# A change to a kernel

A Trainium2 kernel in raw Bass. Each change is traced through the code before it is run; then its result is given, and at the end why.

## The kernel

This version passes the check below. Parts that the changes do not touch are left out, as marked.

~~~python
import concourse.bass as bass
from concourse import mybir
from contextlib import ExitStack
F32 = mybir.dt.float32
BF16 = mybir.dt.bfloat16
ALU = mybir.AluOpType
ACT = mybir.ActivationFunctionType
AX_X = mybir.AxisListType.X
EPS = 1e-5
ROUND = 1.5 * 2.0 ** 23
QMAX = 127.0
def started(value):
    return not isinstance(value, int) or value > 0
# ... lines 14 to 17 left out
def attention_block(nc, x, ctx, g_xattn, wq, wk, wv, wo, gq, gk, x1):
    B, SQ, DM = x.shape
    _, SK, DC = ctx.shape
    D = gq.shape[0]
    INNER = wq.shape[1]
    H = INNER // D
    P = 128
    PAIRS = B // 2
    QT = 2 * SQ
    G = 4
    NG = H // G
    UNITS = 2 * NG
    CM = DM // P
    CC = DC // P
    KVT = -(-SK // P)
    KV = [min(P, SK - t * P) for t in range(KVT)]
    SKP = SK + SK % 2
    NT = DM // P
    ctx_rows = ctx.rearrange("b s d -> (b s) d")
    x_rows = x.rearrange("b s d -> (b s) d")
    def shared_uses(prefetch):
# ... lines 39 to 53 stand in the diff
                  + [("q", NG, h) for h in range(G)] + [("qss", NG)])
    AT_FIRST = {k: n for n, k in enumerate(first_uses)}
# ... lines 56 to 59 left out
    def use(i, key):
        if isinstance(i, int) and i < 0:
            return AT_FIRST[key], AT_FIRST[key] % 2
# ... lines 63 to 68 stand in the diff
        def sem(name):
            return stack.enter_context(nc.semaphore(name))
        wk_hi, wk_lo = sb("wk_hi", [P, CC, INNER], BF16), sb("wk_lo", [P, CC, INNER], BF16)
        wq_hi, wq_lo = sb("wq_hi", [P, CM, INNER], BF16), sb("wq_lo", [P, CM, INNER], BF16)
        wv_hi, wv_lo = sb("wv_hi", [P, CC, INNER], BF16), sb("wv_lo", [P, CC, INNER], BF16)
        wo_hi, wo_lo = sb("wo_hi", [P, H, DM], BF16), sb("wo_lo", [P, H, DM], BF16)
        work = sb("work", [P, 2 * INNER], F32)
        stage = work[:, :].rearrange("p (s n) -> p s n", s=2)
        khat = work[:, 0:2 * KVT * G * D].rearrange("p (u t n) -> p u t n", u=2, t=KVT)
        ksq = work[:, 2 * KVT * G * D:2 * KVT * G * D + 2 * G * D].rearrange("p (s n) -> p s n", s=2)
        assert 2 * KVT * G * D + 2 * G * D <= 2 * INNER
        ctx_raw = sb("ctx_raw", [P, 2, KVT, DC], F32)
        nat_hi, nat_lo = sb("nat_hi", [P, 2, KVT, DC], BF16), sb("nat_lo", [P, 2, KVT, DC], BF16)
        ctxT_hi, ctxT_lo = sb("ctxT_hi", [P, 2, CC, SKP], BF16), sb("ctxT_lo", [P, 2, CC, SKP], BF16)
        xin = sb("xin", [SQ, 2, DM], F32)
        xT_hi, xT_lo = sb("xT_hi", [P, CM, QT], BF16), sb("xT_lo", [P, CM, QT], BF16)
# ... lines 85 to 91 stand in the diff
        yT = sb("yT", [P, NT, QT], F32)
        xres = sb("xres", [SQ, 2, DM], F32)
        ident, ones = sb("ident", [P, P], F32), sb("ones", [P, 2], F32)
        minus_half = sb("minus_half", [P, 8], F32)
        g_row = sb("g_row", [P, 3], F32)
        gqk, gate = sb("gqk", [P, 1], F32), sb("gate", [P, 1], F32)
# ... lines 98 to 104 stand in the diff
            return stack.enter_context(nc.psum_tensor(name, [P, 512], F32))
        keys_ps = [bank(f"keys_ps{n}") for n in range(2)]
        turn_ps = [bank(f"turn_ps{n}") for n in range(2)]
        score_ps = [bank(f"score_ps{n}") for n in range(2)]
# ... lines 109 to 112 left out
        consts_ready, ident_zero, small_in = sem("consts_ready"), sem("ident_zero"), sem("small_in")
# ... lines 114 to 122 left out
        kvar_done, krs_done, khat_done = sem("kvar_done"), sem("krs_done"), sem("khat_done")
        turned, turn_hi, turn_lo = sem("turned"), sem("turn_hi"), sem("turn_lo")
        scored, nmax_done, nbias_done = sem("scored"), sem("nmax_done"), sem("nbias_done")
        exp_done, rden_done, prob_done = sem("exp_done"), sem("rden_done"), sem("prob_done")
        shared_done, shared_free = sem("shared_done"), sem("shared_free")
        ctxT_hi_done, xT_hi_done, u_hi_done = sem("ctxT_hi_done"), sem("xT_hi_done"), sem("u_hi_done")
        q_hi_done, q_sq_done, o_hi_done = sem("q_hi_done"), sem("q_sq_done"), sem("o_hi_done")
        qvar_done, qrs_done = sem("qvar_done"), sem("qrs_done")
# ... lines 131 to 142 left out
        def _(sp):
# ... lines 144 to 156 left out
            def store(i, b):
                sp.wait_ge(shared_free, use(i, ("yt", b))[0] + 1)
# ... lines 159 to 168 left out
            with sp.Fori(0, PAIRS - 1) as i:
                for b in range(2):
                    sp.wait_ge(ctxT_hi_done, (i * 2 + b + 1) * CC)
# ... lines 172 to 180 left out
            for b in range(2):
                store(PAIRS - 1, b)
            for b in range(2):
                sp.wait_ge(x1_out[b], PAIRS * 16)
        @block.tensor
        def _(eng):
            pe = nc.tensor
# ... lines 188 to 194 stand in the diff
                out = keys_ps[(KVT * u + t) % 2][0:KV[t], :]
                for c in range(CC):
                    cols = slice(t * P, t * P + KV[t])
                    last = product(pe, out, ctxT_hi[:, b, c, cols], ctxT_lo[:, b, c, cols],
                                   wk_hi[:, c, hg * 512:(hg + 1) * 512], wk_lo[:, c, hg * 512:(hg + 1) * 512],
# ... lines 200 to 206 stand in the diff
                    eng.wait_ge(turn_lo, n - 1)
                for t in range(KVT):
                    last = pe.transpose(turn_ps[h % 2][:, t * P:t * P + KV[t]],
# ... lines 210 to 217 stand in the diff
                product(pe, score_ps[h % 2][0:SQ, 0:SK], qT_hi[:, h, qs], qT_lo[:, h, qs],
# ... lines 219 to 234 stand in the diff
                for t in range(KVT):
                    cols, rows = slice(c * P, (c + 1) * P), slice(0, KV[t])
                    last = product(pe, shared_ps[k][:, 0:G * SQ], nat_hi[rows, b, t, cols], nat_lo[rows, b, t, cols],
                                   pT_hi[rows, t, :], pT_lo[rows, t, :], t == 0, t == KVT - 1)
                last.then_inc(shared_done, 1)
            def turn_ctx(i, b):
                for c in range(CC):
                    n, k = use(i, ("ctx", b, c))
                    if c == 0:
                        eng.wait_ge(ctx_in[b], (i + 2) * 32)
                    if started(n - 1):
                        eng.wait_ge(shared_free, n - 1)
                    for t in range(KVT):
                        last = pe.transpose(shared_ps[k][:, t * P:t * P + KV[t]],
                                            ctx_raw[0:KV[t], b, t, c * P:(c + 1) * P], ident[0:KV[t], 0:KV[t]])
                    last.then_inc(shared_done, 1)
            def turn_x(i, b):
                n, k = use(i, ("x", b))
                eng.wait_ge(xhat_ready, (i + 1) * 2 + b + 1)
                if started(n - 1):
                    eng.wait_ge(shared_free, n - 1)
                for c in range(CM):
                    last = pe.transpose(shared_ps[k][:, c * SQ:(c + 1) * SQ],
                                        xin[:, b, c * P:(c + 1) * P], ident[0:SQ, 0:SQ])
                last.then_inc(shared_done, 1)
            def queries(i, hg):
                w = hg % NG
                for h in range(G):
                    n, k = use(i, ("q", hg, h))
                    if hg == NG and h == 0:
                        eng.wait_ge(shared_free, use(i, ("x", 1))[0] + 1)
                    if started(n - 1):
                        eng.wait_ge(shared_free, n - 1)
                    cols = slice((w * G + h) * D, (w * G + h + 1) * D)
                    for c in range(CM):
# ... lines 270 to 279 stand in the diff
                                         qsq[:, h, b * SQ:(b + 1) * SQ], ones[:, 0:1], start=True, stop=True)
                last.then_inc(shared_done, 1)
            def heads_out(i, hg):
                for h in range(G):
                    n, k = use(i, ("o", hg, h))
                    if h == 0:
                        eng.wait_ge(shared_free, use(i, ("u", 2 * hg + 1, CC - 1))[0] + 1)
                    if started(n - 1):
                        eng.wait_ge(shared_free, n - 1)
                    cols = slice((hg * G + h) * D, (hg * G + h + 1) * D)
                    for c in range(CC):
                        last = product(pe, shared_ps[k][:, 0:QT], wv_hi[:, c, cols], wv_lo[:, c, cols],
                                       uT_hi[:, c, h, :], uT_lo[:, c, h, :], c == 0, c == CC - 1)
                    last.then_inc(shared_done, 1)
            def project(i):
                for m in range(NT):
                    n, k = use(i, ("y", m))
                    if started(n - 1):
                        eng.wait_ge(shared_free, n - 1)
                    for h in range(H):
                        if m == 0 and h == H - 1:
                            eng.wait_ge(shared_free, use(i, ("o", NG - 1, G - 1))[0] + 1)
                        last = product(pe, shared_ps[k][:, 0:QT], wo_hi[:, h, m * P:(m + 1) * P],
                                       wo_lo[:, h, m * P:(m + 1) * P], oT_hi[:, h, :], oT_lo[:, h, :],
                                       h == 0, h == H - 1)
                    last.then_inc(shared_done, 1)
                for b in range(2):
                    n, k = use(i, ("yt", b))
                    eng.wait_ge(shared_free, use(i, ("y", NT - 1))[0] + 1)
                    if started(n - 1):
                        eng.wait_ge(shared_free, n - 1)
                    for m in range(NT):
                        last = pe.transpose(shared_ps[k][0:SQ, m * P:(m + 1) * P],
                                            yT[:, m, b * SQ:(b + 1) * SQ], ident[:, :])
# ... lines 314 to 354 stand in the diff
        @block.scalar
        def _(eng):
            act = nc.scalar
            def copy(out, in_):
                return act.activation(out, in_, ACT.Copy)
            def square_keys(i, u, t):
                n = i * (UNITS * KVT) + (KVT * u + t)
                k = (KVT * u + t) % 2
# ... lines 363 to 384 stand in the diff
                eng.wait_ge(shared_done, n + 1)
                copy(uT_hi[:, c, :, (u % 2) * SQ:(u % 2 + 1) * SQ],
                     shared_ps[k][:, 0:G * SQ].rearrange("p (h q) -> p h q", h=G)).then_inc(u_hi_done, 1)
            def turn_ctx_hi(i, b):
                for c in range(CC):
                    n, k = use(i, ("ctx", b, c))
                    eng.wait_ge(shared_done, n + 1)
                    copy(ctxT_hi[:, b, c, 0:SK], shared_ps[k][:, 0:SK]).then_inc(ctxT_hi_done, 1)
# ... lines 393 to 397 left out
            def queries_hi(i, hg):
                for h in range(G):
                    n, k = use(i, ("q", hg, h))
                    eng.wait_ge(shared_done, n + 1)
                    act.activation(qsq[:, h, :], shared_ps[k][:, 0:QT], ACT.Square).then_inc(q_sq_done, 1)
                    act.activation(qT_hi[:, h, :], shared_ps[k][:, 0:QT], ACT.Copy,
                                   scale=gqk[:, 0:1]).then_inc(q_hi_done, 1)
            def heads_out_hi(i, hg):
                for h in range(G):
                    n, k = use(i, ("o", hg, h))
                    eng.wait_ge(shared_done, n + 1)
# ... lines 409 to 441 stand in the diff
            for n, (src, hi, lo) in enumerate(pieces):
# ... lines 443 to 454 stand in the diff
        @block.vector
        def _(eng):
# ... lines 457 to 459 left out
            def sum_keys(i, u, t):
                n = i * (UNITS * KVT) + (KVT * u + t)
                k = (KVT * u + t) % 2
                eng.wait_ge(ksq_done, n + 1)
                dve.tensor_reduce(kss[0:KV[t], k, :], ksq[0:KV[t], k, :].rearrange("p (h d) -> p h d", h=G),
                                  AX_X, ALU.add).then_inc(kss_done, 1)
            def scale_keys(i, u, t):
                n = i * (UNITS * KVT) + (KVT * u + t)
                k = (KVT * u + t) % 2
                eng.wait_ge(krs_done, n + 1)
                rs = krs[0:KV[t], k, :].unsqueeze(2).broadcast_to([KV[t], G, D])
                dve.tensor_tensor(khat[0:KV[t], u % 2, t, :].rearrange("p (h d) -> p h d", h=G),
# ... lines 472 to 497 stand in the diff
                eng.wait_ge(u_hi_done, i * (UNITS * CC) + (u * CC + c + 1))
                cols = slice((u % 2) * SQ, (u % 2 + 1) * SQ)
                low(uT_lo[:, c, :, cols], shared_ps[k][:, 0:G * SQ].rearrange("p (h q) -> p h q", h=G),
                    uT_hi[:, c, :, cols]).then_inc(shared_free, 1)
            def turn_ctx_lo(i, b):
                for c in range(CC):
                    n, k = use(i, ("ctx", b, c))
                    eng.wait_ge(ctxT_hi_done, ((i + 1) * 2 + b) * CC + c + 1)
                    low(ctxT_lo[:, b, c, 0:SK], shared_ps[k][:, 0:SK],
                        ctxT_hi[:, b, c, 0:SK]).then_inc(shared_free, 1)
            def turn_x_lo(i, b):
# ... lines 509 to 511 left out
                low(xT_lo[:, :, cols], shared_ps[k][:, 0:CM * SQ].rearrange("p (c q) -> p c q", c=CM),
                    xT_hi[:, :, cols]).then_inc(shared_free, 1)
            def x_stats(i, b):
                eng.wait_ge(x_in[b], (i + 2) * 16)
                dve.bn_stats(ln_st[:, b, :], xin[:, b, :]).then_inc(ln_st_done, 1)
                eng.wait_ge(ln_st_done, (i + 1) * 2 + b + 1)
                eng.sem_inc(dve_passed, 1)
                dve.bn_aggr(ln_mv[:, b, :], ln_st[:, b, :]).then_inc(ln_mv_done, 1)
            def queries_lo(i, hg):
                for h in range(G):
                    n, k = use(i, ("q", hg, h))
                    eng.wait_ge(q_hi_done, (i * NG + hg) * G + h + 1)
# ... lines 524 to 529 stand in the diff
                                  ALU.add).then_inc(shared_free, 1)
            def heads_out_lo(i, hg):
                for h in range(G):
                    n, k = use(i, ("o", hg, h))
                    eng.wait_ge(o_hi_done, i * H + hg * G + h + 1)
                    low(oT_lo[:, hg * G + h, :], shared_ps[k][:, 0:QT],
                        oT_hi[:, hg * G + h, :]).then_inc(shared_free, 1)
            def residual(i):
                for m in range(NT):
                    n, k = use(i, ("y", m))
                    eng.wait_ge(shared_done, n + 1)
                    dve.tensor_copy(yT[:, m, :], shared_ps[k][:, 0:QT]).then_inc(shared_free, 1)
                for b in range(2):
# ... lines 543 to 545 left out
                    dve.scalar_tensor_tensor(out=xres[:, b, :], in0=shared_ps[k][0:SQ, :], scalar=gate[0:SQ, 0:1],
                                             in1=xres[:, b, :], op0=ALU.mult,
# ... lines 548 to 590 stand in the diff
            dve.tensor_tensor(gqk[:, :], g_row[:, 0:1], g_row[:, 1:2], ALU.mult).then_inc(gqk_ready, 1)
            turn_ctx_lo(-1, 0), turn_ctx_lo(-1, 1), turn_x_lo(-1, 0), turn_x_lo(-1, 1)
            for n, (src, hi, lo) in enumerate(pieces):
                eng.wait_ge(w_hi_done, n + 1)
# ... lines 595 to 607 stand in the diff
        @block.gpsimd
        def _(eng):
            pool = nc.gpsimd
            def key_scale(i, u, t):
                n = i * (UNITS * KVT) + (KVT * u + t)
                k = (KVT * u + t) % 2
                eng.wait_ge(kss_done, n + 1)
                eng.sem_inc(pool_passed, 1)
                pool.tensor_scalar(kvar[0:KV[t], k, :], kss[0:KV[t], k, :], 1.0 / D, EPS,
                                   ALU.mult, ALU.add).then_inc(kvar_done, 1)
                eng.wait_ge(kvar_done, n + 1)
                pool.tensor_tensor(krs[0:KV[t], k, :], kvar[0:KV[t], k, :], minus_half[0:KV[t], 0:G],
                                   ALU.pow).then_inc(krs_done, 1)
# ... lines 621 to 627 stand in the diff
                eng.sem_inc(pool_passed, 1)
# ... lines 629 to 631 left out
                pool.tensor_tensor(ln_rstd[:, b:b + 1], ln_var[:, b:b + 1], minus_half[0:SQ, 0:1],
                                   ALU.pow).then_inc(ln_rstd_done, 1)
# ... lines 634 to 637 left out
            def split_ctx(i, b):
                eng.wait_ge(ctx_in[b], (i + 2) * 32)
                eng.sem_inc(pool_passed, 1)
                if not (isinstance(i, int) and i < 0):
                    eng.wait_ge(shared_done, use(i, ("u", UNITS - 2 + b, CC - 1))[0] + 1)
                    eng.sem_inc(pool_passed, 1)
                for part, (rows, tiles) in enumerate(((P, slice(0, KVT - 1)), (KV[-1], slice(KVT - 1, KVT)))):
# ... lines 645 to 647 left out
                    last = pool.tensor_tensor(nat_lo[0:rows, b, tiles, :], raw, nat_hi[0:rows, b, tiles, :],
                                              ALU.subtract)
# ... lines 650 to 678 stand in the diff
def ffn_block(nc, x1, g_ffn, w_gate, w_up, w_down, out):
    TOK, DM = x1.shape
    F = w_gate.shape[0]
    P = 128
    TILES = TOK // P
    CM, FT = DM // P, F // P
    CH = 512
# ... lines 686 to 691 left out
    with ExitStack() as stack:
        def sb(name, shape, dt):
            return stack.enter_context(nc.sbuf_tensor(name, shape, dt))
# ... lines 695 to 700 left out
        ident, ones = sb("ident2", [P, P], F32), sb("ones2", [P, P], F32)
        minus_half = sb("minus_half2", [P, 1], F32)
# ... lines 703 to 722 left out
        small_in, gate_ready, consts_ready, ident_zero = (
# ... lines 724 to 767 left out
        def _(eng):
            pool = nc.gpsimd
            pool.memset(ident[:, :], 0.0).then_inc(ident_zero, 1)
            pool.memset(ones[:, :], 1.0).then_inc(consts_ready, 1)
            pool.memset(minus_half[:, :], -0.5).then_inc(consts_ready, 1)
# ... lines 773 to 776 left out
            def layernorm(t, s):
                eng.wait_ge(mv_done, t + 1)
                eng.sem_inc(pool_passed, 1)
                pool.tensor_scalar(var[:, :], mv[:, 1:2], EPS, None, ALU.add).then_inc(var_done, 1)
                eng.wait_ge(var_done, t + 1)
                pool.tensor_tensor(rstd[:, :], var[:, :], minus_half[:, :], ALU.pow).then_inc(rstd_done, 1)
                eng.wait_ge(rstd_done, t + 1)
                eng.sem_inc(pool_passed, 1)
                pool.tensor_scalar(xin[:, s, :], xin[:, s, :], mv[:, 0:1], rstd[:, 0:1],
                                   ALU.subtract, ALU.mult).then_inc(xhat_done, 1)
# ... lines 787 to 792 left out
        def _(eng):
# ... lines 794 to 798 left out
            for w in range(3):
                eng.wait_ge(tern, w + 1)
                for a in range(CM if w < 2 else FT):
                    for o in range(0, FT if w < 2 else CM, OB):
                        if started(n - 1):
                            eng.wait_ge(w_ready, n - 1)
                        for k in range(OB):
                            last = pe.transpose(turn_ps[n % 2][:, k * P:(k + 1) * P],
# ... lines 807 to 907 left out
            def x_stats(t, s):
                eng.wait_ge(xin_in[s], (t - s) * 8 + 16)
                dve.bn_stats(st[:, :], xin[:, s, :]).then_inc(st_done, 1)
                eng.wait_ge(st_done, t + 1)
                eng.sem_inc(dve_passed, 1)
                dve.bn_aggr(mv[:, :], st[:, :]).then_inc(mv_done, 1)
# ... lines 914 to 986 left out
def build(nc, x, ctx, g_xattn, g_ffn, wq, wk, wv, wo, gq, gk, w_gate, w_up, w_down, out):
    B, SQ, DM = x.shape
# ... lines 989 to 1007 left out
~~~

## The check

Each version is built for the chip and then run in the instruction-level simulator with its race detector on. The run must end, and the outputs must be finite and agree with the reference within bounds. A version can fail by a data race, a semaphore race, a deadlock, NaN or inf, wrong values, a read of memory that it has not written, or a refusal by the build. The simulator fills memory that was never written with NaN and refuses most reads of bytes that still belong to an earlier tile.

## Change 1, to the kernel above

~~~diff
--- before.py
+++ after.py
@@ -39,15 +39,14 @@
         order = []
         for u in range(UNITS):
             order += [("u", u, c) for c in range(CC)]
+            if u % 2 == 0 and (u // 2 + 1 < NG or prefetch):
+                order += [("q", u // 2 + 1, h) for h in range(G)] + [("qss", u // 2 + 1)]
+            if u % 2 == 1:
+                order += [("o", u // 2, h) for h in range(G)]
+            if prefetch and u == UNITS - 4:
+                order += [("ctx", 0, c) for c in range(CC)]
             if prefetch and u == UNITS - 3:
-                order += [("ctx", 0, c) for c in range(CC)]
-            if prefetch and u == UNITS - 2:
                 order += [("ctx", 1, c) for c in range(CC)] + [("x", 0), ("x", 1)]
-            if u % 2 == 1:
-                hg = u // 2 + 1
-                if hg < NG or prefetch:
-                    order += [("q", hg, h) for h in range(G)] + [("qss", hg)]
-                order += [("o", hg - 1, h) for h in range(G)]
         order += [("y", n) for n in range(NT)] + [("yt", b) for b in range(2)]
         return order
     first_uses = ([("ctx", b, c) for b in range(2) for c in range(CC)] + [("x", 0), ("x", 1)]
@@ -63,6 +62,12 @@
         last = isinstance(i, int) and i == PAIRS - 1
         k = (AT_LAST if last else AT_LOOP)[key] + len(first_uses)
         return i * USES + k, k % 2
+    def prob_turn(i, u, h):
+        last = isinstance(i, int) and i == PAIRS - 1 and u == UNITS - 1
+        return i * (2 * G * UNITS) + (2 * G * (u + 1) + h) - (G if last else 0)
+    def key_turn(i, u, h):
+        first = isinstance(i, int) and i < 0 and u == UNITS
+        return i * (2 * G * UNITS) + (2 * G * u - G + h) + (G if first else 0)
     with ExitStack() as stack:
         def sb(name, shape, dt):
             return stack.enter_context(nc.sbuf_tensor(name, shape, dt))
@@ -85,7 +90,7 @@
         qT_hi, qT_lo = sb("qT_hi", [P, G, QT], BF16), sb("qT_lo", [P, G, QT], BF16)
         qsq = sb("qsq", [P, G, QT], F32)
         kT_hi, kT_lo = sb("kT_hi", [P, G, SKP], BF16), sb("kT_lo", [P, G, SKP], BF16)
-        prob = sb("prob", [SQ, G, KVT * P], F32)
+        prob = sb("prob", [SQ, 2, G, KVT * P], F32)
         pT_hi, pT_lo = sb("pT_hi", [P, KVT, G * SQ], BF16), sb("pT_lo", [P, KVT, G * SQ], BF16)
         uT_hi, uT_lo = sb("uT_hi", [P, CC, G, QT], BF16), sb("uT_lo", [P, CC, G, QT], BF16)
         oT_hi, oT_lo = sb("oT_hi", [P, H, QT], BF16), sb("oT_lo", [P, H, QT], BF16)
@@ -98,7 +103,7 @@
         ln_st, ln_mv = sb("ln_st", [SQ, 2, 6], F32), sb("ln_mv", [SQ, 2, 2], F32)
         ln_var, ln_rstd = sb("ln_var", [SQ, 2], F32), sb("ln_rstd", [SQ, 2], F32)
         kss, kvar, krs = (sb(n, [P, 2, G], F32) for n in ("kss", "kvar", "krs"))
-        qvar, qrs = sb("qvar", [SQ, 2 * G], F32), sb("qrs", [SQ, 2 * G], F32)
+        qvar, qrs = sb("qvar", [SQ, 2 * G], F32), sb("qrs", [SQ, 2, 2 * G], F32)
         nmax, nbias = sb("nmax", [SQ, UNITS * G], F32), sb("nbias", [SQ, UNITS * G], F32)
         den, rden = sb("den", [SQ, UNITS * G], F32), sb("rden", [SQ, UNITS * G], F32)
         def bank(name):
@@ -188,7 +193,7 @@
             def keys(i, u, t):
                 v = u % UNITS
                 hg, b, n = v // 2, v % 2, i * (UNITS * KVT) + (KVT * u + t)
-                if u >= UNITS and t == 0:
+                if UNITS <= u < UNITS + 2 and t == 0:
                     eng.wait_ge(shared_free, use(i, ("ctx", b, CC - 1))[0] + 1)
                 if started(n - 1):
                     eng.wait_ge(khat_done, n - 1)
@@ -200,7 +205,7 @@
                                    c == 0, c == CC - 1)
                 last.then_inc(keys_done, 1)
             def turn_keys(i, u, h):
-                n = i * (2 * G * UNITS) + (2 * G * u + h)
+                n = key_turn(i, u, h)
                 if h == 0:
                     eng.wait_ge(khat_done, i * (UNITS * KVT) + KVT * (u + 1))
                 if started(n - 1):
@@ -210,8 +215,8 @@
                                         khat[0:KV[t], u % 2, t, h * D:(h + 1) * D], ident[0:KV[t], 0:KV[t]])
                 last.then_inc(turned, 1)
             def scores(i, u, h):
-                hg, b = u // 2, u % 2
-                eng.wait_ge(turn_lo, i * (2 * G * UNITS) + (2 * G * u + h + 1))
+                b = u % 2
+                eng.wait_ge(turn_lo, key_turn(i, u, h) + 1)
                 if h >= 2:
                     eng.wait_ge(exp_done, i * (UNITS * G) + (G * u + h - 1))
                 qs = slice(b * SQ, (b + 1) * SQ)
@@ -219,16 +224,16 @@
                         kT_hi[:, h, 0:SK], kT_lo[:, h, 0:SK], True, True).then_inc(scored, 1)
             def turn_probs(i, u, h):
                 eng.wait_ge(prob_done, i * (UNITS * G) + (G * u + h + 1))
-                eng.wait_ge(turn_lo, i * (2 * G * UNITS) + (2 * G * u + G + h - 1))
+                eng.wait_ge(turn_lo, prob_turn(i, u, h) - 1)
                 for t in range(KVT):
                     last = pe.transpose(turn_ps[h % 2][:, t * SQ:(t + 1) * SQ],
-                                        prob[:, h, t * P:(t + 1) * P], ident[0:SQ, 0:SQ])
+                                        prob[:, u % 2, h, t * P:(t + 1) * P], ident[0:SQ, 0:SQ])
                 last.then_inc(turned, 1)
             def mixed(i, u, c):
                 b = u % 2
                 if c == 0:
                     eng.wait_ge(nat_ready, i * 2 + b + 1)
-                    eng.wait_ge(turn_lo, i * (2 * G * UNITS) + (2 * G * u + 2 * G))
+                    eng.wait_ge(turn_lo, prob_turn(i, u, G - 1) + 1)
                 n, k = use(i, ("u", u, c))
                 if started(n - 1):
                     eng.wait_ge(shared_free, n - 1)
@@ -270,10 +275,10 @@
                         last = product(pe, shared_ps[k][:, 0:QT], wq_hi[:, c, cols], wq_lo[:, c, cols],
                                        xT_hi[:, c, :], xT_lo[:, c, :], c == 0, c == CM - 1)
                     last.then_inc(shared_done, 1)
+            def query_squares(i, hg):
                 n, k = use(i, ("qss", hg))
                 eng.wait_ge(q_sq_done, (i * NG + hg + 1) * G)
-                if started(n - 1):
-                    eng.wait_ge(shared_free, n - 1)
+                eng.wait_ge(shared_free, n - 1)
                 for b in range(2):
                     for h in range(G):
                         last = pe.matmul(shared_ps[k][0:SQ, b * G + h:b * G + h + 1],
@@ -314,41 +319,52 @@
                     last.then_inc(shared_done, 1)
             def pair(i, last_pair):
                 for u in range(UNITS):
-                    ahead2, ahead1 = u + 2 < UNITS or not last_pair, u + 1 < UNITS or not last_pair
-                    scores(i, u, 0), scores(i, u, 1)
-                    if ahead2:
-                        keys(i, u + 2, 0)
-                    scores(i, u, 2), scores(i, u, 3)
-                    if ahead2:
-                        keys(i, u + 2, 1)
+                    ahead1, ahead2, ahead3 = (u + k < UNITS or not last_pair for k in (1, 2, 3))
+                    more_queries = u % 2 == 0 and (u // 2 + 1 < NG or not last_pair)
                     turn_probs(i, u, 0), turn_probs(i, u, 1)
-                    if ahead2:
-                        keys(i, u + 2, 2)
+                    if ahead3:
+                        keys(i, u + 3, 0)
                     turn_probs(i, u, 2), turn_probs(i, u, 3)
                     if ahead1:
-                        turn_keys(i, u + 1, 0), turn_keys(i, u + 1, 1)
+                        scores(i, u + 1, 0), scores(i, u + 1, 1)
+                    if ahead3:
+                        keys(i, u + 3, 1)
                     mixed(i, u, 0)
+                    if ahead2:
+                        turn_keys(i, u + 2, 0), turn_keys(i, u + 2, 1)
                     if ahead1:
-                        turn_keys(i, u + 1, 2), turn_keys(i, u + 1, 3)
+                        scores(i, u + 1, 2), scores(i, u + 1, 3)
                     mixed(i, u, 1)
+                    if more_queries:
+                        queries(i, u // 2 + 1)
+                    if ahead2:
+                        turn_keys(i, u + 2, 2), turn_keys(i, u + 2, 3)
+                    if ahead3:
+                        keys(i, u + 3, 2)
+                    if more_queries:
+                        query_squares(i, u // 2 + 1)
+                    if u % 2 == 1:
+                        heads_out(i, u // 2)
+                    if not last_pair and u == UNITS - 4:
+                        turn_ctx(i, 0)
                     if not last_pair and u == UNITS - 3:
-                        turn_ctx(i, 0)
-                    if not last_pair and u == UNITS - 2:
                         turn_ctx(i, 1), turn_x(i, 0), turn_x(i, 1)
-                    if u % 2 == 1:
-                        if u // 2 + 1 < NG or not last_pair:
-                            queries(i, u // 2 + 1)
-                        heads_out(i, u // 2)
                 project(i)
             eng.wait_ge(consts_ready, 4)
             turn_ctx(-1, 0), turn_ctx(-1, 1), turn_x(-1, 0), turn_x(-1, 1)
             eng.wait_ge(w_lo_done, len(pieces))
-            for u in range(UNITS, UNITS + 2):
+            for u in range(UNITS, UNITS + 3):
                 for t in range(KVT):
                     keys(-1, u, t)
-            queries(-1, NG)
+                if u == UNITS:
+                    queries(-1, NG), query_squares(-1, NG)
+                if u == UNITS + 1:
+                    for h in range(G):
+                        turn_keys(-1, UNITS, h)
             for h in range(G):
-                turn_keys(-1, UNITS, h)
+                scores(-1, UNITS, h)
+            for h in range(G):
+                turn_keys(-1, UNITS + 1, h)
             with eng.Fori(0, PAIRS - 1) as i:
                 pair(i, False)
             pair(PAIRS - 1, True)
@@ -363,22 +379,23 @@
                 eng.wait_ge(keys_done, n + 1)
                 act.activation(ksq[0:KV[t], k, :], keys_ps[k][0:KV[t], :], ACT.Square).then_inc(ksq_done, 1)
             def turn_keys_hi(i, u, h):
-                eng.wait_ge(turned, i * (2 * G * UNITS) + (2 * G * u + h + 1))
+                eng.wait_ge(turned, key_turn(i, u, h) + 1)
                 copy(kT_hi[:, h, 0:SK], turn_ps[h % 2][:, 0:SK]).then_inc(turn_hi, 1)
             def turn_probs_hi(i, u, h):
-                eng.wait_ge(turned, i * (2 * G * UNITS) + (2 * G * u + G + h + 1))
+                eng.wait_ge(turned, prob_turn(i, u, h) + 1)
                 copy(pT_hi[:, :, h * SQ:(h + 1) * SQ],
                      turn_ps[h % 2][:, 0:KVT * SQ].rearrange("p (t q) -> p t q", t=KVT)).then_inc(turn_hi, 1)
             def softmax_exp(i, u, h):
-                col, r = G * u + h, (u % 2) * G + h
-                eng.wait_ge(nbias_done, i * (UNITS * G) + (col + 1))
-                act.activation(prob[:, h, 0:SK], score_ps[h % 2][0:SQ, 0:SK], ACT.Exp,
-                               bias=nbias[:, col:col + 1], scale=qrs[:, r:r + 1],
+                v = u % UNITS
+                col, r = G * v + h, (v % 2) * G + h
+                eng.wait_ge(nbias_done, i * (UNITS * G) + (G * u + h + 1))
+                act.activation(prob[:, v % 2, h, 0:SK], score_ps[h % 2][0:SQ, 0:SK], ACT.Exp,
+                               bias=nbias[:, col:col + 1], scale=qrs[:, v // 2 % 2, r:r + 1],
                                accum_out=den[:, col:col + 1]).then_inc(exp_done, 1)
             def normalise(i, u, h):
-                col = G * u + h
-                eng.wait_ge(rden_done, i * (UNITS * G) + (col + 1))
-                act.activation(prob[:, h, 0:SK], prob[:, h, 0:SK], ACT.Copy,
+                col = G * (u % UNITS) + h
+                eng.wait_ge(rden_done, i * (UNITS * G) + (G * u + h + 1))
+                act.activation(prob[:, u % 2, h, 0:SK], prob[:, u % 2, h, 0:SK], ACT.Copy,
                                scale=rden[:, col:col + 1]).then_inc(prob_done, 1)
             def mixed_hi(i, u, c):
                 n, k = use(i, ("u", u, c))
@@ -409,33 +426,38 @@
                     copy(oT_hi[:, hg * G + h, :], shared_ps[k][:, 0:QT]).then_inc(o_hi_done, 1)
             def pair(i, last_pair):
                 for u in range(UNITS):
-                    ahead2, ahead1 = u + 2 < UNITS or not last_pair, u + 1 < UNITS or not last_pair
-                    softmax_exp(i, u, 0), softmax_exp(i, u, 1)
-                    if ahead2:
-                        square_keys(i, u + 2, 0)
-                    normalise(i, u, 0), normalise(i, u, 1)
-                    softmax_exp(i, u, 2), softmax_exp(i, u, 3)
-                    if ahead2:
-                        square_keys(i, u + 2, 1)
-                    normalise(i, u, 2), normalise(i, u, 3)
+                    ahead1, ahead2, ahead3 = (u + k < UNITS or not last_pair for k in (1, 2, 3))
+                    more_queries = u % 2 == 0 and (u // 2 + 1 < NG or not last_pair)
                     turn_probs_hi(i, u, 0), turn_probs_hi(i, u, 1)
-                    if ahead2:
-                        square_keys(i, u + 2, 2)
+                    if ahead3:
+                        square_keys(i, u + 3, 0)
                     turn_probs_hi(i, u, 2), turn_probs_hi(i, u, 3)
                     if ahead1:
-                        turn_keys_hi(i, u + 1, 0), turn_keys_hi(i, u + 1, 1)
+                        softmax_exp(i, u + 1, 0), softmax_exp(i, u + 1, 1)
+                    if ahead3:
+                        square_keys(i, u + 3, 1)
+                    if ahead1:
+                        normalise(i, u + 1, 0), normalise(i, u + 1, 1)
                     mixed_hi(i, u, 0)
+                    if ahead2:
+                        turn_keys_hi(i, u + 2, 0), turn_keys_hi(i, u + 2, 1)
                     if ahead1:
-                        turn_keys_hi(i, u + 1, 2), turn_keys_hi(i, u + 1, 3)
+                        softmax_exp(i, u + 1, 2), softmax_exp(i, u + 1, 3)
                     mixed_hi(i, u, 1)
+                    if ahead1:
+                        normalise(i, u + 1, 2), normalise(i, u + 1, 3)
+                    if more_queries:
+                        queries_hi(i, u // 2 + 1)
+                    if ahead2:
+                        turn_keys_hi(i, u + 2, 2), turn_keys_hi(i, u + 2, 3)
+                    if ahead3:
+                        square_keys(i, u + 3, 2)
+                    if u % 2 == 1:
+                        heads_out_hi(i, u // 2)
+                    if not last_pair and u == UNITS - 4:
+                        turn_ctx_hi(i, 0)
                     if not last_pair and u == UNITS - 3:
-                        turn_ctx_hi(i, 0)
-                    if not last_pair and u == UNITS - 2:
                         turn_ctx_hi(i, 1), turn_x_hi(i, 0), turn_x_hi(i, 1)
-                    if u % 2 == 1:
-                        if u // 2 + 1 < NG or not last_pair:
-                            queries_hi(i, u // 2 + 1)
-                        heads_out_hi(i, u // 2)
             eng.wait_ge(small_in, 48)
             act.activation(gate[:, :], g_row[:, 2:3], ACT.Tanh).then_inc(gate_ready, 1)
             turn_ctx_hi(-1, 0), turn_ctx_hi(-1, 1), turn_x_hi(-1, 0), turn_x_hi(-1, 1)
@@ -443,12 +465,19 @@
                 eng.wait_ge(w_in[n % 2], 16 * (n // 2 + 1))
                 copy(hi, staged(n, hi)).then_inc(w_hi_done, 1)
             eng.wait_ge(gqk_ready, 1)
-            for u in range(UNITS, UNITS + 2):
+            for u in range(UNITS, UNITS + 3):
                 for t in range(KVT):
                     square_keys(-1, u, t)
-            queries_hi(-1, NG)
+                if u == UNITS:
+                    queries_hi(-1, NG)
+                if u == UNITS + 1:
+                    for h in range(G):
+                        turn_keys_hi(-1, UNITS, h)
             for h in range(G):
-                turn_keys_hi(-1, UNITS, h)
+                softmax_exp(-1, UNITS, h)
+                normalise(-1, UNITS, h)
+            for h in range(G):
+                turn_keys_hi(-1, UNITS + 1, h)
             with eng.Fori(0, PAIRS - 1) as i:
                 pair(i, False)
             pair(PAIRS - 1, True)
@@ -472,26 +501,27 @@
                                   keys_ps[k][0:KV[t], :].rearrange("p (h d) -> p h d", h=G),
                                   rs, ALU.mult).then_inc(khat_done, 1)
             def turn_keys_lo(i, u, h):
-                eng.wait_ge(turn_hi, i * (2 * G * UNITS) + (2 * G * u + h + 1))
+                eng.wait_ge(turn_hi, key_turn(i, u, h) + 1)
                 low(kT_lo[:, h, 0:SK], turn_ps[h % 2][:, 0:SK], kT_hi[:, h, 0:SK]).then_inc(turn_lo, 1)
             def turn_probs_lo(i, u, h):
-                eng.wait_ge(turn_hi, i * (2 * G * UNITS) + (2 * G * u + G + h + 1))
+                eng.wait_ge(turn_hi, prob_turn(i, u, h) + 1)
                 cols = slice(h * SQ, (h + 1) * SQ)
                 low(pT_lo[:, :, cols], turn_ps[h % 2][:, 0:KVT * SQ].rearrange("p (t q) -> p t q", t=KVT),
                     pT_hi[:, :, cols]).then_inc(turn_lo, 1)
             def row_max(i, u, h):
-                col, r = G * u + h, (u % 2) * G + h
+                v = u % UNITS
+                col, r, n = G * v + h, (v % 2) * G + h, i * (UNITS * G) + (G * u + h + 1)
                 if h == 0:
                     eng.wait_ge(qrs_done, i * NG + u // 2 + 1)
-                eng.wait_ge(scored, i * (UNITS * G) + (col + 1))
+                eng.wait_ge(scored, n)
                 dve.tensor_reduce(nmax[:, col:col + 1], score_ps[h % 2][0:SQ, 0:SK], AX_X, ALU.max,
                                   negate=True).then_inc(nmax_done, 1)
-                eng.wait_ge(nmax_done, i * (UNITS * G) + (col + 1))
-                dve.tensor_tensor(nbias[:, col:col + 1], nmax[:, col:col + 1], qrs[:, r:r + 1],
+                eng.wait_ge(nmax_done, n)
+                dve.tensor_tensor(nbias[:, col:col + 1], nmax[:, col:col + 1], qrs[:, v // 2 % 2, r:r + 1],
                                   ALU.mult).then_inc(nbias_done, 1)
             def row_sum(i, u, h):
-                col = G * u + h
-                eng.wait_ge(exp_done, i * (UNITS * G) + (col + 1))
+                col = G * (u % UNITS) + h
+                eng.wait_ge(exp_done, i * (UNITS * G) + (G * u + h + 1))
                 dve.reciprocal(rden[:, col:col + 1], den[:, col:col + 1]).then_inc(rden_done, 1)
             def mixed_lo(i, u, c):
                 n, k = use(i, ("u", u, c))
@@ -524,6 +554,7 @@
                     dve.scalar_tensor_tensor(out=qT_lo[:, h, :], in0=shared_ps[k][:, 0:QT], scalar=gqk[:, 0:1],
                                              in1=qT_hi[:, h, :], op0=ALU.mult,
                                              op1=ALU.subtract).then_inc(shared_free, 1)
+            def query_squares_out(i, hg):
                 n, k = use(i, ("qss", hg))
                 eng.wait_ge(shared_done, n + 1)
                 dve.tensor_scalar(qvar[:, :], shared_ps[k][0:SQ, 0:2 * G], D * EPS, None,
@@ -548,43 +579,48 @@
                                              op1=ALU.add).then_inc(shared_free, 1)
             def pair(i, last_pair):
                 for u in range(UNITS):
-                    ahead2, ahead1 = u + 2 < UNITS or not last_pair, u + 1 < UNITS or not last_pair
-                    row_max(i, u, 0), row_max(i, u, 1)
-                    row_sum(i, u, 0), row_sum(i, u, 1)
+                    ahead1, ahead2, ahead3 = (u + k < UNITS or not last_pair for k in (1, 2, 3))
+                    more_queries = u % 2 == 0 and (u // 2 + 1 < NG or not last_pair)
+                    turn_probs_lo(i, u, 0), turn_probs_lo(i, u, 1)
+                    if ahead3:
+                        sum_keys(i, u + 3, 0)
+                    turn_probs_lo(i, u, 2), turn_probs_lo(i, u, 3)
+                    if ahead1:
+                        row_max(i, u + 1, 0), row_max(i, u + 1, 1)
+                    if ahead3:
+                        scale_keys(i, u + 3, 0)
+                    if ahead1:
+                        row_sum(i, u + 1, 0), row_sum(i, u + 1, 1)
+                    if ahead3:
+                        sum_keys(i, u + 3, 1)
+                    mixed_lo(i, u, 0)
                     if ahead2:
-                        sum_keys(i, u + 2, 0)
-                    row_max(i, u, 2), row_max(i, u, 3)
+                        turn_keys_lo(i, u + 2, 0), turn_keys_lo(i, u + 2, 1)
+                    if ahead3:
+                        scale_keys(i, u + 3, 1)
+                    if ahead1:
+                        row_max(i, u + 1, 2), row_max(i, u + 1, 3)
+                    mixed_lo(i, u, 1)
+                    if ahead1:
+                        row_sum(i, u + 1, 2), row_sum(i, u + 1, 3)
+                    if more_queries:
+                        queries_lo(i, u // 2 + 1)
                     if ahead2:
-                        scale_keys(i, u + 2, 0)
-                    row_sum(i, u, 2), row_sum(i, u, 3)
-                    if ahead2:
-                        sum_keys(i, u + 2, 1)
-                    turn_probs_lo(i, u, 0)
-                    if ahead2:
-                        scale_keys(i, u + 2, 1)
-                    turn_probs_lo(i, u, 1)
-                    if ahead2:
-                        sum_keys(i, u + 2, 2)
-                    turn_probs_lo(i, u, 2)
-                    if ahead2:
-                        scale_keys(i, u + 2, 2)
-                    turn_probs_lo(i, u, 3)
-                    if ahead1:
-                        turn_keys_lo(i, u + 1, 0), turn_keys_lo(i, u + 1, 1)
-                    mixed_lo(i, u, 0)
-                    if ahead1:
-                        turn_keys_lo(i, u + 1, 2), turn_keys_lo(i, u + 1, 3)
-                    mixed_lo(i, u, 1)
-                    if not last_pair and u in (3, 4):
-                        x_stats(i, u - 3)
+                        turn_keys_lo(i, u + 2, 2), turn_keys_lo(i, u + 2, 3)
+                    if ahead3:
+                        sum_keys(i, u + 3, 2)
+                    if more_queries:
+                        query_squares_out(i, u // 2 + 1)
+                    if u % 2 == 1:
+                        heads_out_lo(i, u // 2)
+                    if ahead3:
+                        scale_keys(i, u + 3, 2)
+                    if not last_pair and u in (2, 3):
+                        x_stats(i, u - 2)
+                    if not last_pair and u == UNITS - 4:
+                        turn_ctx_lo(i, 0)
                     if not last_pair and u == UNITS - 3:
-                        turn_ctx_lo(i, 0)
-                    if not last_pair and u == UNITS - 2:
                         turn_ctx_lo(i, 1), turn_x_lo(i, 0), turn_x_lo(i, 1)
-                    if u % 2 == 1:
-                        if u // 2 + 1 < NG or not last_pair:
-                            queries_lo(i, u // 2 + 1)
-                        heads_out_lo(i, u // 2)
                 residual(i)
             x_stats(-1, 0), x_stats(-1, 1)
             eng.wait_ge(small_in, 48)
@@ -595,13 +631,20 @@
                 low(lo, staged(n, hi), hi).then_inc(w_lo_done, 1)
             eng.wait_ge(gqk_ready, 1)
             eng.wait_ge(gate_ready, 1)
-            for u in range(UNITS, UNITS + 2):
+            for u in range(UNITS, UNITS + 3):
                 for t in range(KVT):
                     sum_keys(-1, u, t)
                     scale_keys(-1, u, t)
-            queries_lo(-1, NG)
+                if u == UNITS:
+                    queries_lo(-1, NG), query_squares_out(-1, NG)
+                if u == UNITS + 1:
+                    for h in range(G):
+                        turn_keys_lo(-1, UNITS, h)
             for h in range(G):
-                turn_keys_lo(-1, UNITS, h)
+                row_max(-1, UNITS, h)
+                row_sum(-1, UNITS, h)
+            for h in range(G):
+                turn_keys_lo(-1, UNITS + 1, h)
             with eng.Fori(0, PAIRS - 1) as i:
                 pair(i, False)
             pair(PAIRS - 1, True)
@@ -621,7 +664,7 @@
             def query_scale(i, hg):
                 n, k = use(i, ("qss", hg))
                 eng.wait_ge(shared_free, n + 1)
-                pool.tensor_tensor(qrs[:, :], qvar[:, :], minus_half[0:SQ, :], ALU.pow).then_inc(qrs_done, 1)
+                pool.tensor_tensor(qrs[:, hg % 2, :], qvar[:, :], minus_half[0:SQ, :], ALU.pow).then_inc(qrs_done, 1)
             def layernorm(i, b):
                 n = (i + 1) * 2 + b + 1
                 eng.wait_ge(ln_mv_done, n)
@@ -650,29 +693,31 @@
                 last.then_inc(nat_ready, 1)
             def pair(i, last_pair):
                 for u in range(UNITS):
-                    ahead2 = u + 2 < UNITS or not last_pair
-                    if ahead2:
-                        key_scale(i, u + 2, 0), key_scale(i, u + 2, 1), key_scale(i, u + 2, 2)
-                    if not last_pair and u in (3, 4):
-                        layernorm(i, u - 3)
-                    if u % 2 == 1 and (u // 2 + 1 < NG or not last_pair):
+                    ahead1, ahead2, ahead3 = (u + k < UNITS or not last_pair for k in (1, 2, 3))
+                    more_queries = u % 2 == 0 and (u // 2 + 1 < NG or not last_pair)
+                    if ahead3:
+                        key_scale(i, u + 3, 0), key_scale(i, u + 3, 1), key_scale(i, u + 3, 2)
+                    if more_queries:
                         query_scale(i, u // 2 + 1)
+                    if not last_pair and u in (2, 3):
+                        layernorm(i, u - 2)
                     if not last_pair and u >= UNITS - 2:
                         split_ctx(i, u - (UNITS - 2))
             pool.memset(ident[:, :], 0.0).then_inc(ident_zero, 1)
             pool.memset(ones[:, :], 1.0).then_inc(consts_ready, 1)
             pool.memset(minus_half[:, :], -0.5).then_inc(consts_ready, 1)
-            pool.memset(prob[:, :, SK:KVT * P], 0.0).then_inc(consts_ready, 1)
+            pool.memset(prob[:, :, :, SK:KVT * P], 0.0).then_inc(consts_ready, 1)
             eng.wait_ge(ident_zero, 1)
             pool.affine_select(out=ident[:, :], in_=ident[:, :], compare_op=ALU.not_equal, fill=1.0, base=0,
                                pattern=[[-1, P]], channel_multiplier=1).then_inc(consts_ready, 1)
             eng.wait_ge(consts_ready, 4)
             layernorm(-1, 0), layernorm(-1, 1)
             split_ctx(-1, 0), split_ctx(-1, 1)
-            for u in range(UNITS, UNITS + 2):
+            for u in range(UNITS, UNITS + 3):
                 for t in range(KVT):
                     key_scale(-1, u, t)
-            query_scale(-1, NG)
+                if u == UNITS:
+                    query_scale(-1, NG)
             with eng.Fori(0, PAIRS - 1) as i:
                 pair(i, False)
             pair(PAIRS - 1, True)
~~~

### Trace

1. Hunks in order.
- `shared_uses`: "q"/"qss" move to even units, "o" stays on odd units, "ctx" 0 and 1 move to UNITS-4 and UNITS-3.
- New `prob_turn`/`key_turn` number the uses of `turn_ps`.
- `prob` gains a two-slot dimension; `qrs` gains two slots.
- `keys` limits its ctx wait to two units. `turn_keys`, `scores`, `turn_probs` and `mixed` use the new numbers.
- `queries` is split, giving `query_squares`.
- Tensor, scalar, vector and gpsimd `pair` bodies and prologues are rescheduled: keys run 3 ahead, turned keys 2, scores/softmax 1.
- `softmax_exp`, `normalise`, `row_max` and `row_sum` wrap by `u % UNITS`.
- `query_scale` writes `qrs[:, hg % 2, :]`; the memset covers both `prob` slots.

2. Constants. The three key tiles give KVT=3, and two `mixed` calls give CC=2. The assert on `work` needs 4096 <= 2*INNER with G*D=512, so INNER is at least 2048. The dimensions are not printed; INNER=2048 gives NG=4 and UNITS=8, used below.

3. Do the turn numbers match issue order?
- Prologue: `key_turn(-1, 8, h)` = -64+64-4+h+4 = 0..3; `key_turn(-1, 9, h)` = -64+72-4+h = 4..7.
- Pair 0, u=0: probs 8..11, keys of unit 2 at 12..15. u=1: probs 16..19, keys of unit 3 at 20..23.
- Loop end: u=6 gives probs 56..59, keys of unit 8 at 60..63; u=7 gives probs 64..67, keys of unit 9 at 68..71. The next pair starts at 72.
- Last pair: u=5 ends with keys of unit 7 at 52..55, u=6 probs are 56..59, and u=7 probs are 64-4 = 60..63.

The sequence is dense and bank `h % 2` equals n%2. Waiting for `turn_lo` of n-1 frees the use two back. Scalar and vector list the same order: four probs, two keys, two keys.

4. Does the shared order match issue? At u=4 tensor issues mixed 0, 1, q 0..3, qss, ctx 0; the list says the same. At u=5: mixed, o, ctx 1, x 0, x 1, again equal. Scalar and vector follow. The last pair drops q at u=6 and the prefetches on both sides. The set of entries is unchanged, so USES and its parity are unchanged.

5. `qT` has one copy: can `queries_hi` overwrite it under `scores`? At even u, scores(u+1, 0..3), the last readers of that group, precede `queries` on tensor. The Trainium skill, in its TensorE page, states that MATMULs start and complete in program order, so a query's `shared_done` follows those reads. `qT_lo` waits `q_hi_done` in turn.

6. Conversely, can scores(u+2, 0) read `qT_lo` early? Before, `heads_out` stood between. Now `query_squares` waits `shared_free, n - 1`; the use n-1 is q head 3, so heads 0..2 are freed. Scores of heads 0 and 1 come next. Heads 2 and 3 come after `mixed(u+1, 0)`, whose index is n+1 or later, so its wait covers at least n, including head 3. In the prologue the scores wait on `turn_lo`, whose increments come after `queries_lo` on the vector queue. Removing `started` is harmless, since n is positive in the prologue.

7. `khat` has two slots while keys run three ahead. scale_keys(u+3) writes the slot of unit u+1. Vector issued turn_keys_lo(u+1, 0..3) in trip u-1, each waiting on `turn_hi`, which waits on `turned`. The transposes that read the slot are finished. In the prologue, unit 10 is scaled after `turn_keys_lo(-1, UNITS, h)`.

8. `kT` is single. turn_keys_hi(u+2, 0) waits for a transpose issued after scores(u+1, 0) and (u+1, 1); heads 2 and 3 are turned after scores(u+1, 2) and (3). The order closes it per head.

9. `score_ps`: scores(u+1, 0) has no exp wait. Tensor has already waited `prob_done` for (u, 3) in `turn_probs`, and that follows exp and max. For h=2 the wait is G*(u+1)+1, exp of head 0. Unit 8 counts as 32 more than unit 0, which is the next pair's unit 0 count.

10. `prob`: softmax_exp(u+1) writes the slot last read by turn_probs(u-1). Scalar waited for all four of those in turn_probs_hi(u-1). `pT` is overwritten only after transposes issued behind mixed(u-1). The padding columns of both slots are zeroed before `consts_ready` reaches 4, for which tensor waits.

11. Do `qrs` slots agree? Writer hg=4 uses slot 0; unit 8 has v=0, slot 0; unit 2 has slot 1 and hg=1. `qrs_done` for unit 8 in the prologue is -4+4+1 = 1; for unit 2 of pair 0 it is 2. `qvar` is rewritten only after row_max of the previous group waited `qrs_done`. The old readers of a slot are behind row_sum's `exp_done` waits, which precede `query_squares_out`.

12. Prefetched context. ctx 0 is turned at u=4, after keys of unit 6 (u=3) and unit 7 (u=4); ctx 1 at u=5, after unit 7. Keys of unit 8 at u=5 and unit 9 at u=6 carry the ctx wait; unit 10 at u=7 follows unit 8 on the same queue, so its skipped wait is already met. `xT` is rewritten at u=5, after queries(3) at u=4; queries(4) at u=6 waits for ("x", 1).

13. Is there a cyclic wait? One trip: probs 0,1 need normalise from trip u-1. keys(u+3, 0) waits scale of (u+2, 1); keys(u+3, 1) waits (u+2, 2), last in vector's preceding trip; keys(u+3, 2) waits (u+3, 0), which vector issues before row_sum. The second score half needs only exp of 0 and 1, which scalar issues before mixed_hi 0. Scalar's exp 2 follows turned keys 0,1, which tensor issues before scores 2. Queries come after mixed 1 on all three engines. Pool's key_scale(u+3, 2) waits sum_keys, which precedes query_squares_out; query_scale then runs before the next row_max. x_stats at u=2,3 feeds layernorm in the same trips, ahead of turn_x at u=5. The waits go backwards everywhere.

14. Prologue: tensor's scores 2 and 3 wait exp 1 and 2; vector alternates row_max and row_sum, scalar exp and normalise, so each head proceeds. turn_keys of unit 9 follows on all three.

15. Remaining places. `project` still has o immediately before y, so n-1 covers heads 12..14 and its explicit wait head 15. `nbias`, `den` and `rden` columns recur a full pair later, behind `exp_done` and `prob_done` chains. The `prob` growth is 6144 bytes per partition; the total cannot be formed from the printed shapes. Operands keep their engines and memories; gpsimd touches only SBUF. The SP load waits are left out; the printed one, on `ctxT_hi_done`, uses unchanged counts.

16. No fault survives. The riskiest new access is scores(u+2, 0) reading `qT` without `heads_out` in between, closed by `eng.wait_ge(shared_free, n - 1)` in `query_squares`. The remaining doubt is the left-out SP lines and the space total. Forecast: the version passes.

Verdict before the run: it passes the check (chance of passing: 86 in 100).

### Result

The version passed the check.

## Why change 1 passed

A near version failed with a data race:

~~~text
RaceCondition: Single-core race (core 0)
WRITE(work) without proper synchronization with prior op READ(work) which is PE instruction #132, but this WRITE is only synchronized with PE instructions through #124.
Prior Instruction I-352 :  PE Matmult out=[dt.float32@turn_ps0_set+128:[[512, 128], [1, 128]]] in=[dt.float32@ident_set:[[128, 128], [1, 128]], dt.float32@work_set+512:[[4096, 128], [1, 128]]] start_tensor_calc=True stop_tensor_calc=True is_transpose=True tile_size=(128, 128) tile_position=(0, 0) 
[cut]
~~~

From that version to this one (the hunks that bear on the fault; 7 others are left out):

~~~diff
--- before.py
+++ after.py
@@ -353,6 +359,7 @@
                 if u == UNITS:
                     queries(-1, NG), query_squares(-1, NG)
-            for h in range(G):
-                turn_keys(-1, UNITS, h)
+                if u == UNITS + 1:
+                    for h in range(G):
+                        turn_keys(-1, UNITS, h)
             for h in range(G):
                 scores(-1, UNITS, h)
@@ -464,6 +471,7 @@
                 if u == UNITS:
                     queries_hi(-1, NG)
-            for h in range(G):
-                turn_keys_hi(-1, UNITS, h)
+                if u == UNITS + 1:
+                    for h in range(G):
+                        turn_keys_hi(-1, UNITS, h)
             for h in range(G):
                 softmax_exp(-1, UNITS, h)
@@ -630,6 +638,7 @@
                 if u == UNITS:
                     queries_lo(-1, NG), query_squares_out(-1, NG)
-            for h in range(G):
-                turn_keys_lo(-1, UNITS, h)
+                if u == UNITS + 1:
+                    for h in range(G):
+                        turn_keys_lo(-1, UNITS, h)
             for h in range(G):
                 row_max(-1, UNITS, h)
~~~

The riskiest place is `khat`: two slots, `u % 2`, while keys now run three units ahead. Unit UNITS+2 therefore reuses the slot of unit UNITS in the prologue. What keeps it right is `if u == UNITS + 1:` followed by `turn_keys_lo(-1, UNITS, h)`. Vector cannot issue `scale_keys(-1, UNITS + 2, t)` until `turn_hi`, and through it `turned`, shows that the transposes have read the slot. In the loop, `turn_keys_lo` of unit u+1 stands in trip u-1, ahead of the scaling of u+3.

The near version turned unit UNITS after all three units. The message's read, `work_set+512` into `turn_ps0_set+128`, fits h=0, t=1, slot 0. The write is unnamed; likely it is `scale_keys(-1, UNITS + 2, 1)`. The last `keys` call of that unit waits only for tile 0 of the same unit, so tile 1 is unordered with the transpose, and tile 0 would already be overwritten.

The near version's numbering is in hunks left out; if it was still the old one, it would also stall: `turn_keys(-1, UNITS + 1, 0)` would wait for `turn_lo` 7 after four increments (not run). `key_turn` removes that.

The rule, from code and message: when one engine rewrites a slot that another engine reads, the rewrite needs a wait that covers the last read.

On a chip. No chip run of this version is shown, and a pass in the simulator leaves that open.

The trace in hindsight. The forecast was right. Step 7 decided it: it names the two `khat` slots, the three-unit lead and the prologue line "unit 10 is scaled after `turn_keys_lo(-1, UNITS, h)`". Step 3 closes the numbering, and its counts recompute.

Step 13 is false in "last in vector's preceding trip": after `scale_keys(i, u + 3, 2)` come `x_stats` at u=2 and 3, `turn_ctx_lo` at u=4, and `turn_ctx_lo` and `turn_x_lo` at u=5. No cycle follows from the turns, since tensor issues them in the same trip, before the next `keys`; `x_stats` waits on loads whose SP lines are left out, and there the pass is the evidence. Step 14's "exp 1 and 2" holds only as counts of `exp_done`: scores 2 and 3 wait for the exp of heads 0 and 1, as step 13 says.

Step 2 guessed INNER=2048; the message's `work` row of 4096 confirms it. Step 16 ranked `qT` as riskiest; the near run shows `khat` breaking. Step 15 rested on left-out SP lines and an unformed space total; the pass settles both for the checker.

To carry over. When a change makes a producer run further ahead of a two-slot buffer, check in the prologue as well as the loop that the rewriting engine has waited for the last read of that slot. When uses of a shared bank are reordered, recount the semaphore numbers from the first use.
